# A change to a kernel

A Trainium2 kernel in raw Bass. Each change is traced through the code before it is run; then its result is given, and at the end why.

## The inputs

From the reference program:

~~~python
kernel_name = 'mk_prb_d1_jaxref_r4_7d77a6'
~~~

The reference program's inputs, by name, type and shape:

~~~text
L0_attn_queries: float32 [4, 1024, 256]
L0_attn_Wq: float32 [256, 1024]
L0_attn_Wkv: float32 [256, 2048]
L0_attn_Wout: float32 [1024, 256]
L0_attn_bout: float32 [256]
L0_ffn_w_gate: float32 [704, 256]
L0_ffn_w_up: float32 [704, 256]
L0_ffn_w_down: float32 [256, 704]
~~~

## The kernel

This version passes the check below. Parts that the changes do not touch are left out, as marked.

~~~python
import math
from contextlib import ExitStack
import numpy as np
import concourse.bass as bass
from concourse import mybir
F32 = mybir.dt.float32
F32R = mybir.dt.float32r
I32 = mybir.dt.int32
ALU = mybir.AluOpType
ACT = mybir.ActivationFunctionType
AX = mybir.AxisListType
P = 128
BATCH, SEQ, D = 4, 1024, 256
HEADS, DH, ROT = 16, 64, 32
INNER = HEADS * DH
FF = 704
BLOCK16 = 16
TOK = BATCH * SEQ
TILES = TOK // P
DC = D // P
FT = -(-FF // P)
FPAD = FT * P
FH = FF // 2
PAIRS = INNER // P
STEPS = BATCH * PAIRS
QT = SEQ // P
WP = 2 * P
GRP = 4
GCOL = GRP * P
SCALE = DH ** -0.5
EPS = 1e-5
EXPONENT = 0x7F800000
ROUND_AT = 1.5 * 2.0 ** 22
TIE_DOWN = 1.0 + 2.0 ** -21
HI, LO = 0, 1
PARTS = ((HI, HI), (LO, HI), (HI, LO))
class Zone:
    def __init__(self, nc, start, size):
        self.nc, self.at, self.end = nc, start, start + size
    def __call__(self, name, shape, dt):
        at, size = self.at, 4 * math.prod(shape[1:])
        self.at += -(-size // 32) * 32
        assert self.at <= self.end, name
        return self.nc.alloc_sbuf_tensor_at(name, shape, dt, offset=at)
class Chain:
    def __init__(self, eng, sem):
        self.eng, self.sem, self.base, self.n = eng, sem, 0, 0
    def turn(self, base):
        self.base, self.n = base, 0
    def mark(self, ins):
        ins.then_inc(self.sem, 1)
        self.n += 1
    def wait(self):
        self.eng.wait_ge(self.sem, self.base + self.n)
    def link(self, ins, beside=None):
        self.mark(ins)
        if beside:
            beside()
        self.wait()
def blocks(ap):
    return ap.rearrange("p (n c) -> p n c", c=BLOCK16)
def spread(ap):
    return ap.unsqueeze(2).to_broadcast([P, ap.shape[1], BLOCK16])
def scale_steps(v, src, tmp):
    nb = src.shape[1] // BLOCK16
    amax, scale, inv, raw = (tmp[k][:, 0:nb] for k in (0, 1, 2, 5))
    return [
        lambda: v.tensor_reduce(amax, blocks(src), axis=AX.X, op=ALU.max, apply_absolute_value=True),
        lambda: v.tensor_scalar(scale, amax, 1.0 / 6.0, 1e-12, ALU.mult, ALU.max),
        lambda: v.tensor_scalar(raw, scale, TIE_DOWN, None, ALU.mult),
        lambda: v.reciprocal(inv, raw),
    ]
def block_scales(nc, chain, src, tmp, beside=()):
    for k, step in enumerate(scale_steps(nc.vector, src, tmp)):
        chain.link(step(), beside[k] if k < len(beside) else None)
def round_steps(v, m_v, src, dst, tmp):
    cols = src.shape[1]
    scale, inv = (a[:, 0:cols // BLOCK16] for a in tmp[1:3])
    y, m = (a[:, 0:cols] for a in tmp[3:5])
    return [
        lambda: v.tensor_tensor(blocks(y), blocks(src), spread(inv), ALU.mult),
        lambda: m_v.tensor_scalar(m.bitcast(I32), y.bitcast(I32), EXPONENT, None, ALU.bitwise_and),
        lambda: m_v.tensor_scalar(m, m, 1.0, ROUND_AT, ALU.max, ALU.mult),
        lambda: v.tensor_tensor(y, y, m, ALU.add),
        lambda: v.tensor_tensor(y, y, m, ALU.subtract),
        lambda: v.tensor_tensor(blocks(dst), blocks(y), spread(scale), ALU.mult),
    ]
def round_blocks(nc, chain, src, dst, tmp, beside=()):
    *steps, last = round_steps(nc.vector, nc.vector, src, dst, tmp)
    for k, step in enumerate(steps):
        chain.link(step(), beside[k] if k < len(beside) else None)
    return last()
SCALE_OPS = 4
X_OPS = SCALE_OPS + 2
H_OPS = SCALE_OPS + 3
def prepare_part(nc, zones, psum, sem, io, kept):
# ... lines 97 to 115 left out
    NX, NW = GRP * D // BLOCK16, FT * D // BLOCK16
# ... lines 117 to 132 left out
    CHUNK = TILES // 4
    TURN_AT = {14: (0,), 18: (1,), 23: (2,), 27: (3,)}
    HIGH_AT = {15: (0,), 19: (1,), 24: (2,), 28: (3,)}
    LOW_AT = {17: (0,), 21: (1,), 26: (2,), 29: (3,)}
    FIRST = (0, 1)
    REST = (1, 4)
    def normed_at(t):
        return () if t < 5 else (2 * t - 2, 2 * t - 1) if t < 10 else (t + 8,) if t + 8 < TILES else ()
    def x_slots():
        table = {t: [] for t in range(TILES)}
        for g in range(TILES // GRP):
            at = 7 if g == 2 else 4 * g - 2 if g else 0
            for wait, steps in ((0, (0, 1)), (1 if g else 0, (2, 3)), (3 if g else 1, (4, 5))):
                table[at + wait] += [(g, k) for k in steps]
        return table
    def outputs(n, kind, w, c):
        src = ps if n < len(units) - 1 else xt_ps[0]
        if kind == "gu":
            yield src[:, 0:FF], [wgT[:, h, c, w, :] for h in (HI, LO)]
        else:
            k = min(4, FT - c)
            yield src[:, 0:k * D], [wdT[:, c * D:(c + k) * D]]
    with nc.Block() as block:
        @block.sync
        def _(sp):
            def store_xT(t):
                sp.wait_ge(t_low, t + 1)
                sp.dma_start(io["xn_scratch"][t], xT[t % 4][:, :, :, :].rearrange("p h c n -> p (h c n)").bitcast(F32)).then_inc(xT_stored[t % 4], 16)
            def store_v(t):
                sp.wait_ge(v_copied, 2 * t + 2)
                sp.dma_start(io["v_scratch"][t], v_out[t % 2][:, :]).then_inc(v_stored[t % 2], 16)
            def load_chunk(k):
                sp.dma_start(x_all[:, k * CHUNK * D:(k + 1) * CHUNK * D].rearrange("p (t d) -> p t d", d=D),
                             io["x"][k * CHUNK * P:(k + 1) * CHUNK * P, :].rearrange("(t p) d -> p t d", p=P)).then_inc(x_in[k], 16)
# ... lines 167 to 184 left out
        @block.gpsimd
        def _(pool):
            used, full = FF % P, FF // P
            nc.gpsimd.memset(w_in[used:P, :, full * D:FT * D], 0.0).then_inc(pads, 1)
            pool.wait_ge(pads, 1)
            nc.gpsimd.memset(wd_in[:, :].rearrange("p (o k) -> p o k", o=DC)[:, :, FF:FPAD], 0.0).then_inc(pads, 1)
            chain = Chain(pool, x_chain)
            def quantise(g):
                group = x_all[:, g * GRP * D:(g + 1) * GRP * D]
                scaled, _, _, added, rounded, last = round_steps(nc.gpsimd, nc.vector, group, group, x_tmp[g % 2])
                pool.wait_ge(x_steps, X_OPS * g + SCALE_OPS)
                scaled().then_inc(y_ready, 1)
                pool.wait_ge(x_steps, X_OPS * (g + 1))
                chain.link(added())
                chain.link(rounded())
                pool.wait_ge(t_turned, GRP * (g + 1))
                last().then_inc(x_quantised, 1)
            for g in range(TILES // GRP):
                quantise(g)
        @block.vector
        def _(dve):
            chain = Chain(dve, chain_s)
            def low_parts(n):
                dve.wait_ge(high_out, n + 1)
                for src, dst in outputs(n, *units[n]):
                    last = nc.vector.tensor_tensor(dst[LO], src, dst[HI].bitcast(F32), ALU.subtract)
                last.then_inc(low_out, 1)
            def low_x(t):
                dve.wait_ge(t_high, t + 1)
                nc.vector.tensor_tensor(xT[t % 4][:, LO, :, :], xt_ps[t % 2][:, 0:D].rearrange("p (c n) -> p c n", c=DC),
                                        xT[t % 4][:, HI, :, :].bitcast(F32), ALU.subtract).then_inc(t_low, 1)
            def x_step(g, k):
                if k == 0:
                    dve.wait_ge(t_normed, GRP * (g + 1))
                    if g >= 2:
                        dve.wait_ge(x_quantised, g - 1)
                else:
                    dve.wait_ge(x_steps, X_OPS * g + k)
                if k == SCALE_OPS:
                    dve.wait_ge(y_ready, g + 1)
                group, tmp = x_all[:, g * GRP * D:(g + 1) * GRP * D], x_tmp[g % 2]
                steps = scale_steps(nc.vector, group, tmp) + round_steps(nc.gpsimd, nc.vector, group, group, tmp)[1:3]
                steps[k]().then_inc(x_steps, 1)
            def row_stats(chunks):
                for k in chunks:
                    dve.wait_ge(x_in[k], 16)
                    for t in range(CHUNK * k, CHUNK * (k + 1)):
                        nc.vector.bn_stats(stats[:, t, :], x_all[:, t * D:(t + 1) * D]).then_inc(stats_done, 1)
            def variance(lo, hi):
                v, at = nc.vector, slice(lo * CHUNK, hi * CHUNK)
                dve.wait_ge(stats_done, CHUNK * hi)
                even, odd = stats[:, at, 1], stats[:, at, 4]
                total, diff, spread, var, root = (a[:, at] for a in ln)
                chain.link(v.tensor_tensor(total, even, odd, ALU.add))
                chain.link(v.tensor_scalar(mean[:, at], total, 0.5, None, ALU.mult))
                chain.link(v.tensor_tensor(diff, even, odd, ALU.subtract))
                chain.link(v.tensor_tensor(spread, stats[:, at, 2], stats[:, at, 5], ALU.add))
                chain.link(v.scalar_tensor_tensor(out=diff, in0=diff, scalar=0.25, in1=diff, op0=ALU.mult, op1=ALU.mult))
                chain.link(v.scalar_tensor_tensor(out=var, in0=spread, scalar=1.0 / D, in1=diff, op0=ALU.mult, op1=ALU.add))
                v.tensor_scalar(var, var, EPS, None, ALU.add).then_inc(var_ready, 1)
            def rstd_shift(n, lo, hi):
                v, at = nc.vector, slice(lo * CHUNK, hi * CHUNK)
                total, _, _, var, root = (a[:, at] for a in ln)
                dve.wait_ge(sd_ready, n + 1)
                chain.link(v.reciprocal(root, root))
                chain.link(v.tensor_tensor(total, root, root, ALU.mult))
                chain.link(v.scalar_tensor_tensor(out=total, in0=total, scalar=-0.5, in1=var, op0=ALU.mult, op1=ALU.mult))
                chain.link(v.scalar_tensor_tensor(out=rstd[:, at], in0=total, scalar=1.5, in1=root, op0=ALU.add, op1=ALU.mult))
                v.scalar_tensor_tensor(out=kept["shift"][:, at], in0=mean[:, at], scalar=-1.0, in1=rstd[:, at],
                                       op0=ALU.mult, op1=ALU.mult).then_inc(ln_ready, 1)
            def weight_links():
                for w in range(3):
                    src, dst = (w_in[:, w, :], wq8[:, w, :]) if w < 2 else (wd_in[:, :], wd8[:, :])
                    dve.wait_ge(w_ff_in[w], 32 if w < 2 else 16)
                    for step in scale_steps(nc.vector, src, tmp):
                        chain.mark(step())
                        yield
                    *steps, last = round_steps(nc.vector, nc.vector, src, dst, tmp)
                    for step in steps:
                        chain.mark(step())
                        yield
                    last().then_inc(quantised, 1)
            row_stats([0])
            variance(*FIRST)
# ... lines 269 to 293 left out
        def _(act):
            def high_parts(n):
                act.wait_ge(turned, n + 1)
                for src, dst in outputs(n, *units[n]):
                    last = nc.scalar.activation(dst[HI], src, ACT.Copy)
                last.then_inc(high_out, 1)
            def normalise(t):
                if t == CHUNK:
                    act.wait_ge(ln_ready, 2)
                at = x_all[:, t * D:(t + 1) * D]
                nc.scalar.activation(at, at, ACT.Identity, bias=kept["shift"][:, t:t + 1], scale=rstd[:, t:t + 1]).then_inc(t_normed, 1)
            def high_x(t):
                act.wait_ge(t_turned, t + 1)
                if t >= 4:
                    act.wait_ge(xT_stored[t % 4], 16 * (t // 4))
                nc.scalar.activation(xT[t % 4][:, HI, :, :], xt_ps[t % 2][:, 0:D].rearrange("p (c n) -> p c n", c=DC),
                                     ACT.Copy).then_inc(t_high, 1)
            def copy_v(t, k):
                act.wait_ge(v_mult, 2 * t + k + 1)
                if k == 0 and t >= 2:
                    act.wait_ge(v_stored[t % 2], 16 * (t // 2))
                nc.scalar.activation(v_out[t % 2][:, k * 512:(k + 1) * 512], v_ps[k][:, :], ACT.Copy).then_inc(v_copied, 1)
            def root(n, lo, hi):
                act.wait_ge(var_ready, n + 1)
                at = slice(lo * CHUNK, hi * CHUNK)
                nc.scalar.activation(ln[4][:, at], ln[3][:, at], ACT.Sqrt).then_inc(sd_ready, 1)
# ... lines 320 to 343 left out
        def _(pe):
            def turn_x(t):
                pe.wait_ge(t_normed, t + 1)
                if t >= 2:
                    pe.wait_ge(t_low, t - 1)
                for c in range(DC):
                    ins = nc.tensor.transpose(xt_ps[t % 2][:, c * P:(c + 1) * P], x_all[:, t * D + c * P:t * D + (c + 1) * P], ident[:, :])
                ins.then_inc(t_turned, 1)
# ... lines 352 to 364 left out
            def turn_w(n):
# ... lines 366 to 374 left out
                else:
                    for j in range(c, min(c + 4, FT)):
                        for o in range(DC):
                            at = (j - c) * D + o * P
                            last = nc.tensor.transpose(dst[:, at:at + P],
                                                       wd8[:, o * FPAD + j * P:o * FPAD + (j + 1) * P], ident[:, :])
                last.then_inc(turned, 1)
            pe.wait_ge(tables_in, 16)
            turn_x(0)
# ... lines 384 to 393 left out
def ffn_part(nc, sb, banks, sem, io, kept, opening):
    NG = TILES // GRP
# ... lines 396 to 420 left out
    HALF = PAIRS * D // 2
    START = 3
    def groups(eng, group):
        for g in range(NG):
            group(g, g % 2)
    def ahead(g, k):
        return type(g) is not int or g + k < NG
    def h_tmp(t):
        return tmp[0], scales[:, t % 2, :], *tmp[2:], tmp[2]
    def x_parts(t):
        return xqT[:, t], x_ps[:, 0:2 * P].rearrange("p (c n) -> p c n", c=DC)
    def vector(dve):
        chain = Chain(dve, chain_s)
        def low_x(n, t):
            dve.wait_ge(x_high, n + 1)
            to, src = x_parts(t)
            nc.vector.tensor_tensor(to[:, LO], src, to[:, HI].bitcast(F32), ALU.subtract).then_inc(x_low, 1)
# ... lines 438 to 460 left out
        groups(dve, group)
    def gpsimd(pool):
        def low_pair(pr):
            u = pr % 2
            pool.wait_ge(wp_high, pr + 1)
            nc.gpsimd.tensor_tensor(wp_hl[:, u, LO, :], wp_in[:, u, :], wp_hl[:, u, HI, :].bitcast(F32),
                                    ALU.subtract).then_inc(wp_low, 1)
        def low_wo(k):
            at = slice(k * HALF, (k + 1) * HALF)
            pool.wait_ge(wo_high, k + 1)
            nc.gpsimd.tensor_tensor(wo[:, LO, at], wo_in[:, at], wo[:, HI, at].bitcast(F32), ALU.subtract).then_inc(wo_low, 1)
        def round_h(n, t):
            *_, rounded, last = round_steps(nc.gpsimd, nc.vector, h[:, :], hq[:, 0:FF], h_tmp(t))
            pool.wait_ge(h_summed, n + 1)
            rounded().then_inc(h_rounded, 1)
            if not (type(n) is int and n == 0):
                pool.wait_ge(h_turned, n)
            pool.wait_ge(h_rounded, n + 1)
            last().then_inc(hq_ready, 1)
        def group(g, u):
            for t in range(GRP):
                round_h(g * GRP + t, t)
                if t == 1:
                    low_pair(g)
                if t == 3 and g in (1, 2):
                    low_wo(g - 1)
        groups(pool, group)
    def scalar(act):
        def high_x(n, t):
            act.wait_ge(x_turned, n + 1)
            to, src = x_parts(t)
            nc.scalar.activation(to[:, HI], src, ACT.Copy).then_inc(x_high, 1)
        def high_pair(pr):
            u = pr % 2
            act.wait_ge(wp_loaded[u], 16 * (pr // 2 + 1))
            if pr >= 2:
                act.wait_ge(wp_stored[u], 16 * (pr // 2))
            nc.scalar.activation(wp_hl[:, u, HI, :], wp_in[:, u, :], ACT.Copy).then_inc(wp_high, 1)
        def high_wo(k):
            if k == 0:
                act.wait_ge(wo_loaded, 16)
            at = slice(k * HALF, (k + 1) * HALF)
            nc.scalar.activation(wo[:, HI, at], wo_in[:, at], ACT.Copy).then_inc(wo_high, 1)
        def copy_rest(g, t):
            act.wait_ge(down_done, g * GRP + t + 1)
            if not (type(g) is int and g * GRP + t < 2):
                act.wait_ge(res_stored[t % 2], 16 * (g * 2 + t // 2))
            nc.scalar.activation(res[:, t % 2, :], down_ps[:, 0:D], ACT.Copy).then_inc(res_ready, 1)
        def high_h(n):
            act.wait_ge(h_turned, n + 1)
            if not (type(n) is int and n == 0):
                act.wait_ge(down_done, n)
            nc.scalar.activation(hT[:, :, :], turn[:, 0:FPAD].rearrange("p (c n) -> p c n", c=FT),
                                 ACT.Copy).then_inc(h_high, 1)
        def silu(n):
            act.wait_ge(gate_up, n + 1)
            if not (type(n) is int and n == 0):
                act.wait_ge(h_done, n)
            nc.scalar.activation(sg[:, :].rearrange("p (a n) -> p a n", a=2), gate_ps[:, :, 0:FH],
                                 ACT.Silu).then_inc(silu_done, 1)
# ... lines 521 to 547 left out
        def turn_x(n):
            if not (type(n) is int and n == 0):
                pe.wait_ge(x_low, n)
            for c in range(DC):
                ins = nc.tensor.transpose(x_ps[:, c * P:(c + 1) * P], x_all[:, n * D + c * P:n * D + (c + 1) * P], ident[:, :])
            ins.then_inc(x_turned, 1)
# ... lines 554 to 567 left out
        def turn_h(n):
            pe.wait_ge(hq_ready, n + 1)
            for j in range(FT):
                ins = nc.tensor.transpose(turn[:, j * P:(j + 1) * P], hq[:, j * P:(j + 1) * P], ident[:, :])
            ins.then_inc(h_turned, 1)
        def down(n):
            pe.wait_ge(h_high, n + 1)
            if not (type(n) is int and n == 0):
                pe.wait_ge(res_ready, n)
            for j in range(FT):
                ins = nc.tensor.matmul(down_ps[:, 0:D], hT[:, j, :], wdT[:, j * D:(j + 1) * D], start=j == 0, stop=j == FT - 1)
            ins.then_inc(down_done, 1)
        def group(g, u):
            for t in range(GRP):
                n = g * GRP + t
                if t + 1 < GRP or ahead(g, 1):
                    gate_and_up(n + 1, (t + 1) % GRP)
                if ahead(g, 1):
                    turn_x(n + GRP)
                if not (type(n) is int and n < 2):
                    down(n - 2)
                if not (type(n) is int and n == 0):
                    turn_h(n - 1)
# ... lines 591 to 601 left out
        def load_pair(pr):
            sp.dma_start(wp_in[:, pr % 2, :], io["w_pairs"][pr]).then_inc(wp_loaded[pr % 2], 16)
        def store_pair(pr):
            sp.wait_ge(wp_low, pr + 1)
            sp.dma_start(io["wp_scratch"][pr], wp_hl[:, pr % 2, :, :].bitcast(F32)).then_inc(wp_stored[pr % 2], 16)
# ... lines 607 to 626 left out
    def job(name, s, k):
        table[name, s, k] = len(table)
# ... lines 629 to 637 left out
ROUNDS = 8
K0, K1, Q0, Q1 = 0, 1, 2, 3
CHUNK_ROUND = {1: K0, 3: K1, 5: Q0, 7: Q1}
SLOTS = 8
QUAD, QROWS, SUMS = 4, P // 4, GCOL // 2
UNITS = 2 * QT
HALVES = 2 * STEPS
SEEDED_EVERY = 2
def attention_part(nc, zones, banks, sem, io, kept, output):
# ... lines 647 to 657 left out
    half_max = small("half_max", [P, 2, 2, GRP, 2], F32)
    max_cols = [small(f"max_cols{i}", [P, QROWS], F32R) for i in range(2)]
    max_turned = [small(f"max_turned{i}", [P, QROWS], F32R) for i in range(2)]
    compact = small("compact", [P, 2, 2, GRP], F32)
    inv_compact = small("inv_compact", [P, 2, 2, GRP], F32)
    parts = [[place(f"{name}{i}", [P, SEQ], F32R) for name in ("q_hi", "q_lo", "k_hi", "k_lo")]
             for i, place in enumerate((left, late, late))]
    q_hi, q_lo, k_hi, k_lo = ([parts[i][k] for i in range(3)] for k in range(4))
    prob = [late(f"prob{i}", [P, 2, GCOL], F32) for i in range(SLOTS)]
    v = [late(f"v{i}", [P, QT, P], F32) for i in range(2)]
    acc = [late(f"acc{i}", [P, 2, GCOL], F32) for i in range(2)]
    sum_rows = [late(f"sum_rows{i}", [P, SUMS], F32) for i in range(2)]
    inv_rows = [late(f"inv_rows{i}", [P, GCOL], F32) for i in range(2)]
    o_raw = [late(f"o_raw{i}", [P, GCOL], F32) for i in range(2)]
    o_norm = [late(f"o_norm{i}", [P, GCOL], F32) for i in range(2)]
    max_all = [late(f"max_all{i}", [P, 2, GCOL], F32R) for i in range(2)]
    bout = late("bout", [P, D], F32)
    rest_x = [late(f"rest_x{i}", [P, D], F32) for i in range(2)]
# ... lines 676 to 685 left out
    res_stored, wp_stored, down_done = kept["res_stored"], kept["wp_stored"], kept["down_done"]
    guessed, half_maxed, max_done, seeded = sem("guessed"), sem("half_maxed"), sem("max_done"), sem("seeded")
    max_turn = sem("max_turn")
    max_stored, max_in = [sem(f"max_stored{i}") for i in range(2)], [sem(f"max_in{i}") for i in range(2)]
    scored, exp_done, pv_done, added = kept["scored"], sem("exp_done"), kept["pv_done"], kept["added"]
    o_copied, sums_copied = sem("o_copied"), sem("sums_copied")
    sum_stored, compact_in, inv_done, inv_stored = sem("sum_stored"), sem("compact_in"), sem("inv_done"), sem("inv_stored")
    inv_spread = [sem(f"inv_spread{i}") for i in range(2)]
    normed = sem("normed")
    o_stored, rest_stored = kept["o_stored"], kept["rest_stored"]
    bout_in, rest_in, biased, rest_added = sem("bout_in"), [sem(f"rest_in{i}") for i in range(2)], sem("biased"), sem("rest_added")
    def ffn_over(eng):
        eng.wait_ge(down_done, TILES)
        for u in range(2):
            eng.wait_ge(res_stored[u], 16 * TILES // 2)
            eng.wait_ge(wp_stored[u], 16 * PAIRS // 2)
    def bank(s, chunk):
        return {K1: banks[:, 5, :], Q0: banks[:, 6, :]}.get(chunk, misc_ps) if s == 0 else misc_ps
    def guess_bank(s, i):
        return s_ps[1] if s == 0 and i % 2 else m_ps
    def scoring(s):
        return 0 <= s < STEPS
    def adds_before(half):
        return half * (QT - 1)
    def begin(pe, name, s, k):
# ... lines 711 to 720 left out
        before, s, k = order[at - 1]
        if before == "chunk":
            pe.wait_ge(lo_done, 4 * s + k + 1)
        else:
            pe.wait_ge(sums_copied, 2 * s + k + 1)
    def project(pe, s, chunk):
        begin(pe, "chunk", s, chunk)
        half = chunk % 2
# ... lines 729 to 740 left out
    def high(act, s, chunk):
        n = 4 * s + chunk
        pos = slice(chunk % 2 * GCOL, (chunk % 2 + 1) * GCOL)
        act.wait_ge(turn_done, n + 1)
        if s >= 3:
            act.wait_ge(scored, (s - 2) * UNITS)
        of_q = chunk in (Q0, Q1)
        to = (q_hi if of_q else k_hi)[s % 3]
        nc.scalar.activation(to[:, pos], bank(s, chunk), ACT.Copy, scale=SCALE if of_q else 1.0).then_inc(hi_done, 1)
    def tensor(pe):
# ... lines 751 to 792 left out
        def values(n):
# ... lines 794 to 802 left out
            for head in range(2):
                at = head * DH
                ins = nc.tensor.matmul(o_ps[head * DH:(head + 1) * DH, :], v[s % 2][:, kt, at:at + DH],
                                       prob[n % SLOTS][:, head, :], start=kt == 0, stop=kt == QT - 1)
            ins.then_inc(pv_done, 1)
        def column_sums(s, half):
            begin(pe, "sum", s, half)
            pe.wait_ge(added, adds_before(2 * s + half + 1))
            for k in range(QUAD):
                ins = nc.tensor.matmul(misc_ps[k * QROWS:(k + 1) * QROWS, 0:SUMS], ones[:, :],
                                       acc[half][:, k // 2, k % 2 * SUMS:(k % 2 + 1) * SUMS], start=True, stop=True)
            ins.then_inc(misc_done, 1)
# ... lines 815 to 835 left out
    def vector(dve):
        def maximum(s, i):
            dve.wait_ge(guessed, s * UNITS + i + 1)
            t, part = divmod(i, 2)
            half = 2 * s + t // GRP
            if half >= 2:
                dve.wait_ge(max_done, half - 1)
            nc.vector.tensor_reduce(half_max[:, half % 2, :, t % GRP, part], guess_bank(s, i), axis=AX.X, op=ALU.max,
                                    negate=True).then_inc(half_maxed, 1)
        def combine(s, half):
            dve.wait_ge(half_maxed, s * UNITS + (half + 1) * QT)
            cols = max_cols[half][:, 0:2 * GRP].rearrange("p (h n) -> p h n", h=2)
            nc.vector.tensor_reduce(cols, half_max[:, half, :, :, :], axis=AX.X, op=ALU.min).then_inc(max_done, 1)
        def turn_max(s, half):
            dve.wait_ge(max_done, 2 * s + half + 1)
            if s:
                dve.wait_ge(max_stored[half], 16 * QUAD * s)
            nc.vector.transpose(max_turned[half][:, :].bitcast(F32), max_cols[half][:, :].bitcast(F32)).then_inc(max_turn, 1)
        def rotate(s, chunk):
            n = 4 * s + chunk
            a = n % 2
            pos = slice(chunk % 2 * GCOL, (chunk % 2 + 1) * GCOL)
            dve.wait_ge(misc_done, job["chunk", s, chunk] + 1)
            nc.vector.tensor_tensor(crossed[a][:, :], bank(s, chunk), rope[:, 1, pos], ALU.mult).then_inc(crossed_done, 1)
            nc.vector.tensor_tensor(bank(s, chunk), bank(s, chunk), rope[:, 0, pos], ALU.mult).then_inc(straight_done, 1)
            dve.wait_ge(crossed_done, n + 1)
            nc.vector.stream_shuffle(shuffled[a][:, :], crossed[a][:, :], [i ^ 1 for i in range(32)]).then_inc(shuffle_done, 1)
        def add_rotated(s, chunk):
            n = 4 * s + chunk
            dve.wait_ge(straight_done, n + 1)
            dve.wait_ge(shuffle_done, n + 1)
            nc.vector.tensor_tensor(bank(s, chunk), bank(s, chunk), shuffled[n % 2][:, :], ALU.add).then_inc(turn_done, 1)
        def low(s, chunk):
            n = 4 * s + chunk
            dve.wait_ge(hi_done, n + 1)
            pos = slice(chunk % 2 * GCOL, (chunk % 2 + 1) * GCOL)
            of_q = chunk in (Q0, Q1)
            hi, lo = (q_hi, q_lo) if of_q else (k_hi, k_lo)
            nc.vector.scalar_tensor_tensor(out=lo[s % 3][:, pos], in0=bank(s, chunk), scalar=SCALE if of_q else 1.0,
                                           in1=hi[s % 3][:, pos].bitcast(F32), op0=ALU.mult, op1=ALU.subtract).then_inc(lo_done, 1)
        def invert(half):
            dve.wait_ge(compact_in, 16 * (half + 1))
            b = half % 2
            nc.vector.reciprocal(inv_compact[:, b, :, :], compact[:, b, :, :]).then_inc(inv_done, 1)
        dve.wait_ge(cleared, 6)
        dve.wait_ge(tables_in, 16)
        rotate(0, K0)
        add_rotated(0, K0)
        for before, chunk in ((K0, K1), (K1, Q0), (Q0, Q1)):
            rotate(0, chunk)
            add_rotated(0, chunk)
            low(0, before)
        low(0, Q1)
        for s in range(-1, STEPS + 1):
            for r in range(ROUNDS):
                if scoring(s + 1):
# ... lines 892 to 908 left out
                if r == 0 and scoring(s - 1):
                    invert(2 * (s - 1))
                if s == STEPS - 1 and r == 5:
                    output["split"](dve, 0)
                if s == STEPS and r == 2:
                    output["sums"](dve, 0, (0, 1, 2))
                    output["split"](dve, 1, (0,))
                    output["sums"](dve, 0, (3,))
                    output["split"](dve, 1, (1, 2, 3))
                if r == 4 and scoring(s - 1):
                    invert(2 * (s - 1) + 1)
    def gpsimd(pool):
        def normalise(half):
            b = half % 2
            pool.wait_ge(inv_spread[b], 32 * (half // 2 + 1))
            pool.wait_ge(o_copied, half + 1)
            if half >= 2:
                pool.wait_ge(o_stored[b], 16 * (half // 2))
            nc.gpsimd.tensor_tensor(o_norm[b][:, :], o_raw[b][:, :], inv_rows[b][:, :], ALU.mult).then_inc(normed, 1)
        def add_tile(n):
            half, kt = divmod(n, QT)
            if kt == 0:
                return
            b = half % 2
            pool.wait_ge(exp_done, n + 1)
            if kt == 1:
                if half >= 2:
                    pool.wait_ge(misc_done, job["sum", half // 2 - 1, b] + 1)
                first = prob[(n - 1) % SLOTS][:, :, :]
            else:
                pool.wait_ge(added, adds_before(half) + kt - 1)
                first = acc[b][:, :, :]
            nc.gpsimd.tensor_tensor(acc[b][:, :, :], first, prob[n % SLOTS][:, :, :], ALU.add).then_inc(added, 1)
        def add_bias(t):
            if t == 0:
                pool.wait_ge(bout_in, 16)
            pool.wait_ge(rest_in[t % 2], 32 * (t // 2 + 1))
            nc.gpsimd.tensor_tensor(rest_x[t % 2][:, :], rest_x[t % 2][:, :], bout[:, :], ALU.add).then_inc(biased, 1)
        def add_rest(t):
            pool.wait_ge(biased, t + 1)
            nc.gpsimd.tensor_tensor(rest[t % 2][:, :], rest[t % 2][:, :], rest_x[t % 2][:, :], ALU.add).then_inc(rest_added, 1)
        ffn_over(pool)
        for s in range(STEPS + 1):
            for r in range(ROUNDS):
                if scoring(s):
                    add_tile(s * UNITS + 2 * r)
                if scoring(s):
                    add_tile(s * UNITS + 2 * r + 1)
                if r == 2 and scoring(s - 1):
                    normalise(2 * (s - 1))
                if r == 3 and scoring(s):
                    add_bias(s)
                if r == 5 and scoring(s):
                    add_rest(s)
                if r == 6 and scoring(s - 1):
                    normalise(2 * (s - 1) + 1)
    def scalar(act):
        def exponent(n):
            act.wait_ge(scored, n + 1)
            if n >= SLOTS:
                act.wait_ge(pv_done, n - SLOTS + 1)
                half, kt = divmod(n - SLOTS, QT)
                act.wait_ge(added, adds_before(half) + max(kt, 1))
            nc.scalar.activation(prob[n % SLOTS][:, :, :], s_ps[n % 2][:, :, :], ACT.Exp).then_inc(exp_done, 1)
        def seed(n):
            s, u = divmod(n, UNITS)
            if u % QT == 1:
                act.wait_ge(max_in[u // QT], 16 * (s + 1))
            if n == 1:
                act.wait_ge(half_maxed, UNITS)
            else:
                act.wait_ge(exp_done, n - 1)
            nc.scalar.activation(s_ps[n % 2][:, :, :], max_all[u // QT][:, :, :].bitcast(F32), ACT.Copy).then_inc(seeded, 1)
        def copy_o(half):
            act.wait_ge(pv_done, (half + 1) * QT)
            if half >= 2:
                act.wait_ge(normed, half - 1)
            nc.scalar.activation(o_raw[half % 2][:, :], o_ps[:, :], ACT.Copy).then_inc(o_copied, 1)
        def copy_sums(half):
            act.wait_ge(misc_done, job["sum", half // 2, half % 2] + 1)
            if half >= 2:
                act.wait_ge(sum_stored, 16 * (half - 1))
            nc.scalar.activation(sum_rows[half % 2][:, :], misc_ps[:, 0:SUMS], ACT.Copy).then_inc(sums_copied, 1)
        for chunk in (K1, Q0, Q1):
            high(act, 0, chunk)
        ffn_over(act)
        for s in range(-1, STEPS + 1):
            for r in range(ROUNDS):
                if scoring(s):
                    exponent(s * UNITS + 2 * r)
                if r == 0 and scoring(s + 1) and s >= 0:
                    high(act, s + 1, Q1)
                if r in (2, 4, 6) and scoring(s + 2):
                    high(act, s + 2, CHUNK_ROUND[r - 1])
                if scoring(s):
                    exponent(s * UNITS + 2 * r + 1)
                    if s * UNITS + 2 * r + 3 < STEPS * UNITS:
                        seed(s * UNITS + 2 * r + 3)
                elif s == -1 and r == ROUNDS - 1:
                    seed(1)
                if s == STEPS - 1 and r in (2, 3, 4, 5):
                    output["scalar"](act, 0, r - 2)
                if r == 0 and scoring(s - 1):
                    copy_o(2 * (s - 1) + 1)
                if s == STEPS and r == 1:
                    for t in range(GRP):
                        output["scalar"](act, 1, t)
                if r == 4 and scoring(s):
                    copy_o(2 * s)
                if r == 2 and scoring(s - 1):
                    copy_sums(2 * (s - 1) + 1)
                if r == 6 and scoring(s):
                    copy_sums(2 * s)
    def load_wqk(sp, s):
        if s >= 2:
            sp.wait_ge(misc_done, job["chunk", s - 2, Q1] + 1)
        else:
            sp.wait_ge(wp_stored[s], 16)
        w = io["wp_scratch"][s % PAIRS].rearrange("p h (c n) -> p h c n", c=DC)
        sp.dma_start(wqk[s % 2][:, :, :, :].rearrange("p h c n -> p (h c) n").bitcast(F32),
                     io["wp_scratch"][s % PAIRS].rearrange("p h (c n) -> p (h c) n", c=DC)[:, :, 0:2 * P]).then_inc(wqk_loaded[s % 2], 16)
    def load_x(sp, b, half):
        if b:
            last = job["chunk", b * PAIRS - 1, Q0 if half == 0 else Q1]
            sp.wait_ge(misc_done, last + 1)
        at = b * QT + 4 * half
        sp.dma_start(xT[:, 4 * half:4 * half + 4, :, :, :].rearrange("p t h c n -> p t (h c n)").bitcast(F32),
                     io["xn_scratch"][at:at + 4].rearrange("t p n -> p t n")).then_inc(x_loaded[half], 16)
    def sync(sp):
        def load_v(s):
            if s >= 2:
                sp.wait_ge(pv_done, (s - 1) * UNITS)
            at = s // PAIRS * QT
            sp.dma_start(v[s % 2][:, :, :], io["v_scratch"][at:at + QT, :, s % PAIRS * P:(s % PAIRS + 1) * P]
                         .rearrange("t p n -> p t n")).then_inc(v_loaded[s % 2], 16)
        def store_sums(half):
            b = half % 2
            sp.wait_ge(sums_copied, half + 1)
            sp.dma_start(io["sum_scratch"][b].rearrange("h (k c) -> (h k) c", k=2), sum_rows[b][0:P:QROWS, :]).then_inc(sum_stored, 16)
            sp.wait_ge(sum_stored, 16 * (half + 1))
            sp.dma_start(compact[:, b, :, :], io["sum_scratch"][b].rearrange("h (p f) -> p h f", f=GRP)).then_inc(compact_in, 16)
        def spread_inverse(half):
            b = half % 2
            sp.wait_ge(inv_done, half + 1)
            sp.dma_start(io["inv_scratch"][b].rearrange("h (p f) -> p h f", f=GRP), inv_compact[:, b, :, :]).then_inc(inv_stored, 16)
            sp.wait_ge(inv_stored, 16 * (half + 1))
            for head in range(2):
                sp.dma_start(inv_rows[b][head * DH:(head + 1) * DH, :],
                             io["inv_scratch"][b, head].partition_broadcast(DH)).then_inc(inv_spread[b], 16)
        def store_o(half):
            s, b = divmod(half, 2)
            sp.wait_ge(normed, half + 1)
            sp.dma_start(io["o_scratch"][s, :, b * GCOL:(b + 1) * GCOL], o_norm[b][:, :]).then_inc(o_stored[b], 16)
        def load_rest(t):
            if t >= 2:
                sp.wait_ge(rest_stored[t % 2], 16 * (t // 2))
            sp.dma_start(rest_x[t % 2][:, :], io["x"][t * P:(t + 1) * P, :]).then_inc(rest_in[t % 2], 16)
            sp.dma_start(rest[t % 2][:, :], io["part_scratch"][t]).then_inc(rest_in[t % 2], 16)
        def store_rest(t):
            sp.wait_ge(rest_added, t + 1)
            sp.dma_start(io["rest_scratch"][t], rest[t % 2][:, :]).then_inc(rest_stored[t % 2], 16)
        def store_max(s, half):
            if s:
                sp.wait_ge(max_in[half], 16 * s)
            sp.wait_ge(max_turn, 2 * s + half + 1)
            for k in range(QUAD):
                sp.dma_start(io["max_scratch"][half, :, :, k * QROWS:(k + 1) * QROWS].rearrange("h t c -> (h t) c"),
                             max_turned[half][k * QROWS:k * QROWS + 2 * GRP, :].bitcast(F32)).then_inc(max_stored[half], 16)
        def spread_max(s, half):
            sp.wait_ge(max_stored[half], 16 * QUAD * (s + 1))
            if s:
                sp.wait_ge(scored, (s - 1) * UNITS + (half + 1) * QT)
            sp.dma_start(max_all[half][:, :, :].rearrange("p h c -> p (h c)").bitcast(F32),
                         io["max_scratch"][half].rearrange("h t p -> (h t p)").partition_broadcast(P)).then_inc(max_in[half], 16)
        ffn_over(sp)
        load_v(0)
        load_v(1)
        sp.dma_start(bout[:, :], io["bout"].partition_broadcast(P)).then_inc(bout_in, 16)
        load_rest(0)
        load_rest(1)
        for s in range(-2, STEPS):
            if scoring(s):
                store_max(s, 1)
            if scoring(s - 1):
                spread_inverse(2 * (s - 1))
            if scoring(s):
                spread_max(s, 1)
            if scoring(s + 1) and s >= 1:
                load_v(s + 1)
            if s == STEPS - 1:
                sp.wait_ge(turn_done, 4 * STEPS)
                sp.wait_ge(scored, s * UNITS)
                for n in range(2):
                    output["load_o"](sp, n)
                    output["load_rest"](sp, n)
            if scoring(s - 1):
                store_sums(2 * (s - 1) + 1)
                store_o(2 * (s - 1))
            if scoring(s + 1):
                store_max(s + 1, 0)
                spread_max(s + 1, 0)
            if scoring(s - 1):
                spread_inverse(2 * (s - 1) + 1)
                store_rest(s - 1)
                if scoring(s + 1):
                    load_rest(s + 1)
            if (s + 3) % PAIRS == 0 and 0 < s + 3 < STEPS:
                load_x(sp, (s + 3) // PAIRS, 0)
            if scoring(s):
                store_sums(2 * s)
            if scoring(s - 1):
                store_o(2 * (s - 1) + 1)
            if (s + 3) % PAIRS == 0 and 0 < s + 3 < STEPS:
                load_x(sp, (s + 3) // PAIRS, 1)
            if scoring(s + 4) and s + 4 >= 2:
                load_wqk(sp, s + 4)
        last = STEPS - 1
        store_rest(last)
        spread_inverse(2 * last)
        output["load_o"](sp, 2)
        store_o(2 * last)
        store_sums(2 * last + 1)
        output["load_rest"](sp, 2)
        output["store"](sp, 0)
        output["load_o"](sp, 3)
        spread_inverse(2 * last + 1)
        store_o(2 * last + 1)
        output["load_rest"](sp, 3)
        output["store"](sp, 1)
    def clear(dve):
        nc.vector.memset(max_cols[0][:, :].bitcast(F32), 0.0).then_inc(cleared, 1)
        nc.vector.memset(max_cols[1][:, :].bitcast(F32), 0.0).then_inc(cleared, 1)
        nc.vector.memset(ones[:, :], 1.0).then_inc(cleared, 1)
        nc.vector.memset(first_row[:, :].bitcast(F32), 0.0).then_inc(cleared, 1)
        dve.wait_ge(cleared, 4)
        for head in range(2):
            nc.vector.memset(first_row[head * DH:head * DH + 1, :].bitcast(F32), 1.0).then_inc(cleared, 1)
    def first_loads(sp):
        load_wqk(sp, 0)
        load_x(sp, 0, 0)
        sp.dma_start(rope[:, :, :].rearrange("p c n -> p (c n)"), io["tables"][:, P:P + 2 * SEQ]).then_inc(tables_in, 16)
        load_x(sp, 0, 1)
        load_wqk(sp, 1)
# ... lines 1152 to 1158 left out
def output_part(nc, zones, banks, sem, io, kept):
    first, left, prob, bound, free = zones
    wo = kept["wo"]
    o_hl = [first("o_hl0", [P, 2, PAIRS, GCOL], F32R), prob("o_hl1", [P, 2, PAIRS, GCOL], F32R)]
    rest = [left(f"rest{i}", [P, GRP, D], F32) for i in range(2)]
    out = [left(f"out{i}", [P, GRP, D], F32) for i in range(2)]
    o_in = [bound("o_in0", [P, PAIRS, GCOL], F32), free("o_in1", [P, PAIRS, GCOL], F32)]
    ps = [banks[:, 3 + t, 0:D] for t in range(GRP)]
    GROUPS = TILES // GRP
    HALVES_OF = PAIRS
    o_loaded, rest_loaded = [sem(f"o_loaded{i}") for i in range(2)], [sem(f"rest_loaded{i}") for i in range(2)]
    o_high, o_low, mult_done, out_ready = sem("oh"), sem("ol"), sem("mult_done"), sem("out_ready")
    stored, o_stored = [sem(f"stored{i}") for i in range(2)], kept["o_stored"]
    def load_o(sp, n):
        b, u = divmod(n, 2)
        if n >= 2:
            sp.wait_ge(o_low, GRP * (n - 1))
        sp.wait_ge(o_stored[u], 16 * HALVES_OF * (b + 1))
        sp.dma_start(o_in[u][:, :, :], io["o_scratch"][b * PAIRS:(b + 1) * PAIRS, :, u * GCOL:(u + 1) * GCOL]
                     .rearrange("s p n -> p s n")).then_inc(o_loaded[u], 16)
    def load_rest(sp, n):
        u = n % 2
        if n >= 2:
            sp.wait_ge(out_ready, GRP * (n - 1))
        for k in range(2):
            sp.wait_ge(kept["rest_stored"][k], 16 * (n + 1) * GRP // 2)
        sp.dma_start(rest[u][:, :, :], io["rest_scratch"][n * GRP:(n + 1) * GRP]
                     .rearrange("t p n -> p t n")).then_inc(rest_loaded[u], 16)
    def store(sp, n):
        sp.wait_ge(out_ready, GRP * (n + 1))
        sp.dma_start(io["out"][n * GRP:(n + 1) * GRP].rearrange("t p n -> p t n"),
                     out[n % 2][:, :, :]).then_inc(stored[n % 2], 16)
    def high(act, n, t):
        u = n % 2
        if t == 0:
            act.wait_ge(o_loaded[u], 16 * (n // 2 + 1))
        if n == 1 and t == 0:
            act.wait_ge(kept["pv_done"], STEPS * UNITS)
            act.wait_ge(kept["added"], HALVES * (QT - 1))
        if n >= 2:
            act.wait_ge(mult_done, GRP * (n - 2) + t + 1)
        cols = slice(t * P, (t + 1) * P)
        nc.scalar.activation(o_hl[u][:, HI, :, cols], o_in[u][:, :, cols], ACT.Copy).then_inc(o_high, 1)
    def split(dve, n, tiles=range(GRP)):
        u = n % 2
        for t in tiles:
            cols = slice(t * P, (t + 1) * P)
            dve.wait_ge(o_high, n * GRP + t + 1)
            nc.vector.tensor_tensor(o_hl[u][:, LO, :, cols], o_in[u][:, :, cols],
                                    o_hl[u][:, HI, :, cols].bitcast(F32), ALU.subtract).then_inc(o_low, 1)
    def sums(dve, n, tiles=range(GRP)):
        u = n % 2
        dve.wait_ge(rest_loaded[u], 16 * (n // 2 + 1))
        if n >= 2:
            dve.wait_ge(stored[u], 16 * (n // 2))
        for t in tiles:
            dve.wait_ge(mult_done, n * GRP + t + 1)
            nc.vector.tensor_tensor(out[u][:, t, :], ps[t], rest[u][:, t, :], ALU.add).then_inc(out_ready, 1)
# ... lines 1217 to 1230 left out
    def sync(sp):
        for n in range(4, GROUPS):
            load_o(sp, n)
            load_rest(sp, n)
            store(sp, n - 2)
        for n in range(GROUPS - 2, GROUPS):
            store(sp, n)
        for u in range(2):
            sp.wait_ge(stored[u], 16 * GROUPS // 2)
    def vector(dve):
        for n in range(2, GROUPS):
            split(dve, n)
            sums(dve, n - 1)
        sums(dve, GROUPS - 1)
    def scalar(act):
        for n in range(2, GROUPS):
            for t in range(GRP):
                high(act, n, t)
    def tensor(pe):
        for n in range(1, GROUPS):
            multiply(pe, n)
    output = {
# ... lines 1253 to 1255 left out
def build(nc, io):
    with ExitStack() as whole:
        def keep(name, shape, dt):
            return whole.enter_context(nc.sbuf_tensor(name, shape, dt))
        def sem(name):
            return whole.enter_context(nc.semaphore(name))
        kept = {
            "ident": keep("ident", [P, P], F32),
            "wo": keep("wo", [P, 2, PAIRS * D], F32R),
        }
        KB = 1024
        base = -(-nc.sbuf_base // 32) * 32
        FIRST, SMALL, LEFT, KEPT, REST = 0, 40 * KB, 47 * KB, 63 * KB, 124 * KB
        def zone(start, size):
            return Zone(nc, base + start, size)
        for name in ("x_low", "silu_done", "h_done", "h_high", "down_done", "res_ready", "wo_low", "misc_done", "turn_done", "scored",
                     "pv_done", "added"):
            kept[name] = sem(name)
        for name, n in (("xT_stored", 4), ("v_stored", 2), ("res_stored", 2), ("wp_stored", 2), ("o_stored", 2),
                        ("rest_stored", 2)):
            kept[name] = [sem(f"{name}{i}") for i in range(n)]
        held = zone(KEPT, REST - KEPT)
        for name, shape, dt in (("x_all", [P, TILES * D], F32), ("wgT", [P, 2, DC, 2, FF], F32R), ("wdT", [P, FT * D], F32),
                                ("mean", [P, TILES], F32), ("rstd", [P, TILES], F32), ("shift", [P, TILES], F32)):
            kept[name] = held(name, shape, dt)
        left = zone(LEFT, 16 * KB)
        kept["p_xT"] = [left(f"p_xT{i}", [P, 2, DC, P], F32R) for i in range(4)]
        kept["v_out"] = [left(f"v_out{i}", [P, INNER], F32) for i in range(2)]
        with ExitStack() as ctx:
            prepare_part(nc, (zone(FIRST, 40 * KB), zone(REST, 67 * KB)),
                         lambda name, shape, dt: ctx.enter_context(nc.psum_tensor(name, shape, dt)), sem, io, kept)
        banks = whole.enter_context(nc.psum_tensor("banks", [P, 8, 512], F32))
# ... lines 1288 to 1294 left out
        with nc.Block() as block:
            @block.sync
            def _(sp):
                f_sp(sp)
                a_sp(sp)
                o_sp(sp)
            @block.gpsimd
            def _(pool):
                f_pool(pool)
                a_pool(pool)
            @block.vector
            def _(dve):
                f_dve(dve)
                a_dve(dve)
                o_dve(dve)
            @block.scalar
            def _(act):
                f_act(act)
                a_act(act)
                o_act(act)
            @block.tensor
            def _(pe):
                f_pe(pe)
                a_pe(pe)
                o_pe(pe)
def shape_constants():
    inv_freq = (np.float32(1.0) / np.float32(10000.0) ** (np.arange(0, ROT, 2, dtype=np.float32) / np.float32(ROT))).astype(np.float32)
    ang = np.arange(SEQ, dtype=np.float32)[:, None] * inv_freq[None, :]
    cos, sin = np.cos(ang), np.sin(ang)
    turn = np.zeros((P, 2, SEQ), np.float32)
    turn[:, 0] = 1.0
    for head in range(2):
        for dim in range(ROT):
            turn[head * DH + dim, 0] = cos[:, dim // 2]
            turn[head * DH + dim, 1] = sin[:, dim // 2] if dim % 2 == 0 else -sin[:, dim // 2]
    return np.concatenate([np.eye(P, dtype=np.float32), turn.reshape(P, 2 * SEQ)], 1)
def kernel(L0_attn_queries, L0_attn_Wq, L0_attn_Wkv, L0_attn_Wout, L0_attn_bout, L0_ffn_w_gate, L0_ffn_w_up, L0_ffn_w_down):
    import concourse.bacc as bacc
    from concourse.bass_utils import run_bass_kernel_spmd
    def by_pair(w):
        return np.asarray(w).reshape(DC, P, PAIRS, P).transpose(2, 1, 0, 3)
# ... lines 1336 to 1350 left out
    io = {k[len("in_"):]: nc.dram_tensor(k, a.shape, F32, kind="ExternalInput").ap() for k, a in arrays.items()}
    io["out"] = nc.dram_tensor("out", (TILES, P, D), F32, kind="ExternalOutput").ap()
    io["wp_scratch"] = nc.dram_tensor("wp_scratch", (PAIRS, P, 2, DC * WP), F32).ap()
    io["xn_scratch"] = nc.dram_tensor("xn_scratch", (TILES, P, 2 * DC * P), F32).ap()
    io["v_scratch"] = nc.dram_tensor("v_scratch", (TILES, P, INNER), F32).ap()
    io["part_scratch"] = nc.dram_tensor("part_scratch", (TILES, P, D), F32).ap()
    io["rest_scratch"] = nc.dram_tensor("rest_scratch", (TILES, P, D), F32).ap()
    io["o_scratch"] = nc.dram_tensor("o_scratch", (STEPS, P, SEQ), F32).ap()
    io["sum_scratch"] = nc.dram_tensor("sum_scratch", (2, 2, GCOL), F32).ap()
    io["max_scratch"] = nc.dram_tensor("max_scratch", (2, 2, GRP, P), F32).ap()
    io["inv_scratch"] = nc.dram_tensor("inv_scratch", (2, 2, GCOL), F32).ap()
# ... lines 1362 to 1365 left out
~~~

## The check

Each version is built for the chip and then run in the instruction-level simulator with its race detector on. The run must end, and the outputs must be finite and agree with the reference within bounds. A version can fail by a data race, a semaphore race, a deadlock, NaN or inf, wrong values, a read of memory that it has not written, or a refusal by the build. The simulator fills memory that was never written with NaN and refuses most reads of bytes that still belong to an earlier tile. The race detector takes semaphore waits and drains, with what follows from them, as order. Queue order serves between TensorE's matmuls and transposes, except in the row-tile case below; on another engine it does not order a compute instruction's write after an earlier compute instruction's read, whatever the distance. It also counts as data races, when nothing orders them, two engines on one PSUM bank and 32-partition quadrant, reads included; two matmuls from different row tiles of one tiling mode into one bank and quadrant; and two Pool instructions in which different Q7 cores both read or both write the same 16 partitions, the cores being counted from each operand's start partition. A wait on an engine's compute instruction covers its earlier compute instructions. Most reads of SBUF or PSUM bytes last written under another tensor's name are refused, padding included.

## Change 1, to the kernel above

~~~diff
--- before.py
+++ after.py
@@ -692,6 +692,7 @@
     sum_stored, compact_in, inv_done, inv_stored = sem("sum_stored"), sem("compact_in"), sem("inv_done"), sem("inv_stored")
     inv_spread = [sem(f"inv_spread{i}") for i in range(2)]
     normed = sem("normed")
+    end_sums, end_compact, end_inv, end_spread = sem("end_sums"), sem("end_compact"), sem("end_inv"), sem("end_spread")
     o_stored, rest_stored = kept["o_stored"], kept["rest_stored"]
     bout_in, rest_in, biased, rest_added = sem("bout_in"), [sem(f"rest_in{i}") for i in range(2)], sem("biased"), sem("rest_added")
     def ffn_over(eng):
@@ -874,7 +875,10 @@
             nc.vector.scalar_tensor_tensor(out=lo[s % 3][:, pos], in0=bank(s, chunk), scalar=SCALE if of_q else 1.0,
                                            in1=hi[s % 3][:, pos].bitcast(F32), op0=ALU.mult, op1=ALU.subtract).then_inc(lo_done, 1)
         def invert(half):
-            dve.wait_ge(compact_in, 16 * (half + 1))
+            if half == HALVES - 1:
+                dve.wait_ge(end_compact, 16)
+            else:
+                dve.wait_ge(compact_in, 16 * (half + 1))
             b = half % 2
             nc.vector.reciprocal(inv_compact[:, b, :, :], compact[:, b, :, :]).then_inc(inv_done, 1)
         dve.wait_ge(cleared, 6)
@@ -920,7 +924,10 @@
     def gpsimd(pool):
         def normalise(half):
             b = half % 2
-            pool.wait_ge(inv_spread[b], 32 * (half // 2 + 1))
+            if half == HALVES - 1:
+                pool.wait_ge(end_spread, 32)
+            else:
+                pool.wait_ge(inv_spread[b], 32 * (half // 2 + 1))
             pool.wait_ge(o_copied, half + 1)
             if half >= 2:
                 pool.wait_ge(o_stored[b], 16 * (half // 2))
@@ -989,6 +996,21 @@
             if half >= 2:
                 act.wait_ge(sum_stored, 16 * (half - 1))
             nc.scalar.activation(sum_rows[half % 2][:, :], misc_ps[:, 0:SUMS], ACT.Copy).then_inc(sums_copied, 1)
+        def finish_last_half():
+            half = HALVES - 1
+            b = half % 2
+            act.wait_ge(sums_copied, half + 1)
+            act.dma_start(io["sum_scratch"][b].rearrange("h (k c) -> (h k) c", k=2), sum_rows[b][0:P:QROWS, :]).then_inc(end_sums, 16)
+            act.wait_ge(end_sums, 16)
+            act.dma_start(compact[:, b, :, :], io["sum_scratch"][b].rearrange("h (p f) -> p h f", f=GRP)).then_inc(end_compact, 16)
+            act.wait_ge(inv_done, half + 1)
+            act.dma_start(io["inv_scratch"][b].rearrange("h (p f) -> p h f", f=GRP), inv_compact[:, b, :, :]).then_inc(end_inv, 16)
+            act.wait_ge(end_inv, 16)
+            for head in range(2):
+                act.dma_start(inv_rows[b][head * DH:(head + 1) * DH, :],
+                              io["inv_scratch"][b, head].partition_broadcast(DH)).then_inc(end_spread, 16)
+            act.wait_ge(normed, half + 1)
+            act.dma_start(io["o_scratch"][half // 2, :, b * GCOL:(b + 1) * GCOL], o_norm[b][:, :]).then_inc(kept["end_o"], 16)
         for chunk in (K1, Q0, Q1):
             high(act, 0, chunk)
         ffn_over(act)
@@ -1017,6 +1039,8 @@
                     copy_o(2 * s)
                 if r == 2 and scoring(s - 1):
                     copy_sums(2 * (s - 1) + 1)
+                if r == 2 and s == STEPS:
+                    finish_last_half()
                 if r == 6 and scoring(s):
                     copy_sums(2 * s)
     def load_wqk(sp, s):
@@ -1127,12 +1151,9 @@
         spread_inverse(2 * last)
         output["load_o"](sp, 2)
         store_o(2 * last)
-        store_sums(2 * last + 1)
         output["load_rest"](sp, 2)
         output["store"](sp, 0)
         output["load_o"](sp, 3)
-        spread_inverse(2 * last + 1)
-        store_o(2 * last + 1)
         output["load_rest"](sp, 3)
         output["store"](sp, 1)
     def clear(dve):
@@ -1173,7 +1194,11 @@
         b, u = divmod(n, 2)
         if n >= 2:
             sp.wait_ge(o_low, GRP * (n - 1))
-        sp.wait_ge(o_stored[u], 16 * HALVES_OF * (b + 1))
+        if n == GROUPS - 1:
+            sp.wait_ge(o_stored[u], 16 * (HALVES_OF * (b + 1) - 1))
+            sp.wait_ge(kept["end_o"], 16)
+        else:
+            sp.wait_ge(o_stored[u], 16 * HALVES_OF * (b + 1))
         sp.dma_start(o_in[u][:, :, :], io["o_scratch"][b * PAIRS:(b + 1) * PAIRS, :, u * GCOL:(u + 1) * GCOL]
                      .rearrange("s p n -> p s n")).then_inc(o_loaded[u], 16)
     def load_rest(sp, n):
@@ -1269,7 +1294,7 @@
         def zone(start, size):
             return Zone(nc, base + start, size)
         for name in ("x_low", "silu_done", "h_done", "h_high", "down_done", "res_ready", "wo_low", "misc_done", "turn_done", "scored",
-                     "pv_done", "added"):
+                     "pv_done", "added", "end_o"):
             kept[name] = sem(name)
         for name, n in (("xT_stored", 4), ("v_stored", 2), ("res_stored", 2), ("wp_stored", 2), ("o_stored", 2),
                         ("rest_stored", 2)):
~~~

### Trace

1. The diff, hunk by hunk.
 - Four semaphores are added: end_sums, end_compact, end_inv, end_spread.
 - invert waits `end_compact` 16 for half HALVES-1, otherwise compact_in.
 - normalise waits `end_spread` 32 for that half, otherwise inv_spread[b].
 - finish_last_half is added on the scalar queue: sum_rows[1], sum_scratch[1], compact[:,1], inv_compact[:,1], inv_scratch[1], inv_rows[1], o_norm[1], o_scratch.
 - It is called at s == STEPS, r == 2, after copy_sums.
 - The SP tail loses store_sums(63), spread_inverse(63), store_o(63).
 - load_o for n == GROUPS-1 waits o_stored[u] one store fewer, plus end_o 16.
 - kept gains end_o.

2. Numbers. STEPS = 4*8 = 32, UNITS = 16, HALVES = 64, GROUPS = 8. The last half is 63 and b = 1. `half // 2` = 31, so o_scratch[31, :, 512:1024] is stored, the same slice store_o(63) used. Names: kept["end_o"] is made in build before the parts run; GROUPS and kept are in scope in output_part. Shapes and access patterns are copied unchanged.

3. Legality. The new DMAs are plain copies between SBUF and DRAM, without cast, transpose or accumulate. The Trainium skill's DMA page says plain transfers issued from ACT take the hardware descriptor path, as those from SP do. No PSUM operand appears. Legal.

4. Who runs the chain now? Scalar at s = 32: r = 0 copy_o(63); r = 1 four `output["scalar"](act, 1, t)`; r = 2 copy_sums(63), then finish_last_half. It waits `sums_copied` 64, which its own 64th copy supplies, so the DMA read of sum_rows[1] follows the write. The compact load follows `end_sums` 16, from one DMA only. The read-back of sum_scratch[1] is therefore complete data.

5. Could the write of sum_scratch[1] overtake the read of it by half 61's compact load? copy_sums(63) waits sum_stored 16*62, which covers only the store of half 61, not its load. SP used to supply the rest: spread_inverse(62) waited inv_done 63 before store_sums(63). On scalar, copy_o(63) waits `normed, half - 1` = 62. The 62nd normed comes from normalise(61), which waited inv_spread[1] 32*31, issued by spread_inverse(61) after inv_done 62, that is after invert(61) waited compact_in 16*62. The load is done; the line in copy_o closes it.

6. The same chain for the other slots with b = 1. compact[:,1] was read by invert(61), before inv_done 62. inv_compact[:,1] was read by the inv_stored DMA of half 61, which SP waited at 16*62 before the spread; invert(63) follows `end_compact`, hence copy_o(63), hence that wait. inv_scratch[1] was read by the two spreads that inv_spread[1] = 992 counts, waited by normalise(61). inv_rows[1] was read by normalise(61) itself, before normed 62. All four are ordered.

7. o_norm[1]: normalise(63) waits o_stored[1] 16*31 = 496. The odd halves 1 to 61 give 31 stores, the last by `store_o(2 * (s - 1) + 1)` at s = 31. The scalar store waits normed 64. Ordered both ways.

8. Concurrent work on SP includes half 62, with b = 0: sum_scratch[0], compact[:,0], inv_scratch[0], inv_rows[0], o_norm[0], o_scratch columns 0:512. These are disjoint from b = 1.

9. Counts. compact_in now ends at 16*63, and invert(62) asks exactly 16*63. inv_spread[0] gets 32*32 for normalise(62); inv_spread[1] ends at 992, asked by normalise(61). sum_stored reaches 16*63; copy_sums asks at most 16*62. Each end_* semaphore has one producer group and a wait for its full total; end_spread's two DMAs are waited at 32. inv_done and normed still come from one engine each. No wait can be met by a different mixture.

10. load_o(7): b = 3, u = 1, so 16*(32-1) = 496, plus end_o 16. load_o(1), (3), (5) ask 128, 256 and 384, all reachable with 31 stores. load_o(6) asks o_stored[0] 512, and even halves 0 to 62 give 32 stores. No wait for o_stored[1] 512 remains in the printed lines.

11. Can scalar's blocking in finish_last_half close a cycle? It needs inv_done 64 and normed 64.
 - invert(63) is at vector s = 32, r = 4. Before it: invert(62), fed by store_sums(62) in SP's s = 31 trip; sums(0), needing mult_done 4 and rest_loaded[0]; split(1), needing o_high 8.
 - o_high 5 to 8 come from scalar r = 1, before the finish. multiply(0) needs o_low from split(0), at vector s = 31, r = 5; the rest of multiply and tensor is left out, but copy_o(63) and copy_sums(63) still precede the finish.
 - normalise(63) follows normalise(62), which needs spread_inverse(62). On SP only store_rest(31) precedes that in the tail, and it needs add_rest(31) from Pool's s = 31.

12. SP beyond that: load_o(2) needs o_low 4; store_o(62) normed 63; load_rest(2) and store(0) out_ready 4; load_o(3) o_low 8. None needs the finish. load_rest(3) needs out_ready 8, hence split(2) and scalar's high(2), which comes after the finish; but the finish waits for nothing SP does after spread_inverse(62). No cycle.

13. Did the removed SP waits protect anything later? load_o(3) overwrites o_in[1], last read by high(1) and split(1); `o_low` 8 covers both, since split follows o_high. load_rest(3) and store(1) rest on out_ready 8. The output buffers' space: o_in[1] was already loaded in the s = 31 trip, rest[1] too; out[1] shares the left zone with the Q/K parts of the steps with `s % 3` = 0, whose last use is scoring. sum_rows, inv_rows and o_norm were live beside load_o(1) before, so no new overlay arises.

14. Completion: end_sums, end_compact, end_inv, end_spread and end_o all have waiters, and the final stored waits follow load_o(7). Five more semaphores against the 256 on the core, of which some are reserved: the full total cannot be formed from the printed lines, but growth is small.

15. Weighing: no fault was found. The riskiest new access is the scalar queue's overwrite of sum_scratch[1] and inv_rows[1] without SP's former waits; `act.wait_ge(normed, half - 1)` in copy_o(63) closes it. The forecast is a pass, with small residual doubt over left-out lines.

Verdict before the run: it passes the check (chance of passing: 93 in 100).

### Result

The version passed the check.

## Why change 1 passed

A near version failed with a semaphore race:

~~~text
SemaphoreRace: Activation (I-13166) increments semaphore 192:sum_stored from 1008 to 1024 and is not ordered after SP (I-3358)'s wait for it >= 1008, which can be met by SP (I-3356) (incremented it to 1008) and also by this update: on hardware the wait may pass after either.
~~~

From that version to this one (the hunks that bear on the fault; 8 others are left out):

~~~diff
--- before.py
+++ after.py
@@ -693,4 +693,5 @@
     inv_spread = [sem(f"inv_spread{i}") for i in range(2)]
     normed = sem("normed")
+    end_sums, end_compact, end_inv, end_spread = sem("end_sums"), sem("end_compact"), sem("end_inv"), sem("end_spread")
     o_stored, rest_stored = kept["o_stored"], kept["rest_stored"]
     bout_in, rest_in, biased, rest_added = sem("bout_in"), [sem(f"rest_in{i}") for i in range(2)], sem("biased"), sem("rest_added")
@@ -918,26 +922,11 @@
                 if r == 4 and scoring(s - 1):
                     invert(2 * (s - 1) + 1)
-    def store_sums(eng, half):
-        b = half % 2
-        eng.wait_ge(sums_copied, half + 1)
-        eng.dma_start(io["sum_scratch"][b].rearrange("h (k c) -> (h k) c", k=2), sum_rows[b][0:P:QROWS, :]).then_inc(sum_stored, 16)
-        eng.wait_ge(sum_stored, 16 * (half + 1))
-        eng.dma_start(compact[:, b, :, :], io["sum_scratch"][b].rearrange("h (p f) -> p h f", f=GRP)).then_inc(compact_in, 16)
-    def spread_inverse(eng, half):
-        b = half % 2
-        eng.wait_ge(inv_done, half + 1)
-        eng.dma_start(io["inv_scratch"][b].rearrange("h (p f) -> p h f", f=GRP), inv_compact[:, b, :, :]).then_inc(inv_stored, 16)
-        eng.wait_ge(inv_stored, 16 * (half + 1))
-        for head in range(2):
-            eng.dma_start(inv_rows[b][head * DH:(head + 1) * DH, :],
-                         io["inv_scratch"][b, head].partition_broadcast(DH)).then_inc(inv_spread[b], 16)
-    def store_o(eng, half):
-        s, b = divmod(half, 2)
-        eng.wait_ge(normed, half + 1)
-        eng.dma_start(io["o_scratch"][s, :, b * GCOL:(b + 1) * GCOL], o_norm[b][:, :]).then_inc(o_stored[b], 16)
     def gpsimd(pool):
         def normalise(half):
             b = half % 2
-            pool.wait_ge(inv_spread[b], 32 * (half // 2 + 1))
+            if half == HALVES - 1:
+                pool.wait_ge(end_spread, 32)
+            else:
+                pool.wait_ge(inv_spread[b], 32 * (half // 2 + 1))
             pool.wait_ge(o_copied, half + 1)
             if half >= 2:
@@ -1008,4 +997,19 @@
                 act.wait_ge(sum_stored, 16 * (half - 1))
             nc.scalar.activation(sum_rows[half % 2][:, :], misc_ps[:, 0:SUMS], ACT.Copy).then_inc(sums_copied, 1)
+        def finish_last_half():
+            half = HALVES - 1
+            b = half % 2
+            act.wait_ge(sums_copied, half + 1)
+            act.dma_start(io["sum_scratch"][b].rearrange("h (k c) -> (h k) c", k=2), sum_rows[b][0:P:QROWS, :]).then_inc(end_sums, 16)
+            act.wait_ge(end_sums, 16)
+            act.dma_start(compact[:, b, :, :], io["sum_scratch"][b].rearrange("h (p f) -> p h f", f=GRP)).then_inc(end_compact, 16)
+            act.wait_ge(inv_done, half + 1)
+            act.dma_start(io["inv_scratch"][b].rearrange("h (p f) -> p h f", f=GRP), inv_compact[:, b, :, :]).then_inc(end_inv, 16)
+            act.wait_ge(end_inv, 16)
+            for head in range(2):
+                act.dma_start(inv_rows[b][head * DH:(head + 1) * DH, :],
+                              io["inv_scratch"][b, head].partition_broadcast(DH)).then_inc(end_spread, 16)
+            act.wait_ge(normed, half + 1)
+            act.dma_start(io["o_scratch"][half // 2, :, b * GCOL:(b + 1) * GCOL], o_norm[b][:, :]).then_inc(kept["end_o"], 16)
         for chunk in (K1, Q0, Q1):
             high(act, 0, chunk)
@@ -1037,7 +1041,5 @@
                     copy_sums(2 * (s - 1) + 1)
                 if r == 2 and s == STEPS:
-                    store_sums(act, 2 * (s - 1) + 1)
-                    spread_inverse(act, 2 * (s - 1) + 1)
-                    store_o(act, 2 * (s - 1) + 1)
+                    finish_last_half()
                 if r == 6 and scoring(s):
                     copy_sums(2 * s)
~~~

The easiest thing to break was the count on semaphores that SP still uses for half 62 while the scalar queue handles half 63. In `store_sums(62)`, SP waits `sum_stored` for 16*63 = 1008. In the near version the scalar queue called `store_sums(act, 2 * (s - 1) + 1)` on the same semaphore. The message names the pair: Activation's update from 1008 to 1024 is not ordered after SP's wait for >= 1008, which either update can meet.

Here `finish_last_half` ends its store with `.then_inc(end_sums, 16)` and waits `act.wait_ge(end_sums, 16)`, so `sum_stored` rises only from SP's DMAs. `end_compact`, `end_inv`, `end_spread` and `end_o` likewise separate the rest; the near version shared those semaphores too, but its message names only `sum_stored`, so races on the others are not shown.

The deciding rule is the message's: a wait must not be meetable by an increment from another queue that is ordered neither after the wait nor after the increments that the wait counts. The Trainium skill's DMA page supports it for the chip: engines finish independently, so two DMAs in flight on one semaphore can fill a count early, and it asks for one semaphore per in-flight slot.

Reuse of the b = 1 buffers is held by `act.wait_ge(normed, half - 1)` in `copy_o(63)`, which asks 62, except for `sum_rows[1]`, held by `copy_sums(63)`'s wait for `sum_stored` 16*62, and `o_norm[1]`, held by `normalise(63)`'s wait for `o_stored[1]` 496.

The trace in hindsight. The forecast was right. Step 9 decided it: each `end_*` semaphore has one producer group and a wait for its full total, while `sum_stored` and `compact_in` stop at 16*63 = 1008. Steps 5 to 7 rightly close the reuse of `sum_scratch[1]`, `inv_rows[1]` and `o_norm[1]` through normed 62 and 496 on `o_stored[1]`. Step 11 rested partly on the left-out tensor and multiply lines, step 13 partly on the left-out zone arguments, and step 14 on an unformed semaphore total; the pass settles these for the build and the simulator only.

To carry over. When one iteration of a DMA chain moves to another queue while the old queue still runs its neighbour, check every shared semaphore: a wait for the neighbour's count must not be reachable by the moved DMA's increment, so the moved chain needs its own semaphores or an order after those waits or after the increments that they count.
